# A change to a kernel

A Trainium2 kernel in raw Bass. Each change is traced through the code before it is run; then its result is given, and at the end why.

## The inputs

From the reference program:

~~~python
kernel_name = 'mk_flamingo_gated_d2_seqx_r8_11a623'
~~~

The reference program's inputs, by name, type and shape:

~~~text
x: float32 [16, 128, 128]
ctx_1024: float32 [16, 128, 128]
g_xattn: float32 [2]
g_ffn: float32 [2]
L0_xattn_Wq: float32 [128, 128]
L0_xattn_bq: float32 [128]
L0_xattn_Wk: float32 [128, 128]
L0_xattn_bk: float32 [128]
L0_xattn_Wv: float32 [128, 128]
L0_xattn_bv: float32 [128]
L0_xattn_Wo: float32 [128, 128]
L0_xattn_bo: float32 [128]
L0_ffn_router_w: float32 [128, 8]
L0_ffn_router_b: float32 [8]
L0_ffn_w1: float32 [8, 128, 1024]
L0_ffn_w2: float32 [8, 512, 128]
L1_xattn_w_q: float32 [128, 128]
L1_xattn_w_k: float32 [128, 128]
L1_xattn_w_v: float32 [128, 128]
L1_xattn_w_o: float32 [128, 128]
L1_ffn_W1: float32 [8, 128, 512]
L1_ffn_b1: float32 [8, 512]
L1_ffn_W2: float32 [8, 512, 128]
L1_ffn_b2: float32 [8, 128]
~~~

## The kernel

This version passes the check below. Parts that the changes do not touch are left out, as marked.

~~~python
import numpy as np
import concourse.bass as bass
from concourse import mybir
from contextlib import ExitStack
STOP = "end"
class Chain:
    def __init__(self, eng, sem):
        self.eng, self.sem, self.base, self.k, self.inside = eng, sem, 0, 0, None
    def link(self, ins):
        ins.then_inc(self.sem, 1)
        self.k += 1
        self.eng.wait_ge(self.sem, self.base + self.k)
    def enter(self, i, per):
        self.inside = (self.base + self.k, per)
        self.base, self.k = self.base + self.k + i * per, 0
    def leave(self, turns):
        start, per = self.inside
        assert self.k == per, (self.k, per)
        self.base, self.k, self.inside = start + per * turns, 0, None
class Lin:
    def __init__(self, j, a, b):
        self.j, self.a, self.b = j, a if j is not None else 0, b
    def __add__(self, n):
        return Lin(self.j, self.a, self.b + n)
    def __sub__(self, n):
        return self + -n
    def __mul__(self, n):
        return Lin(self.j, self.a * n, self.b * n)
    def value(self):
        return self.b if self.j is None else self.j * self.a + self.b
def wait(eng, sem, count):
    if isinstance(count, Lin):
        if count.b <= 0:
            assert count.j is None
            return
        count = count.value()
    elif count <= 0:
        return
    eng.wait_ge(sem, count)
FFN = (512, 512)
def build(nc, A, out):
    f32, bf16, i32 = mybir.dt.float32, mybir.dt.bfloat16, mybir.dt.int32
    ALU, ACT, AX = mybir.AluOpType, mybir.ActivationFunctionType, mybir.AxisListType.X
    ds = bass.ds
    NB, T, D = A["x"].shape
    H, HD = 16, 8
    NE = A["rw"].shape[1]
# ... lines 48 to 50 left out
    G, GB = 4, NB // 4
    GT = GB * T
    NTOK = NB * T
    K = NTOK // T + NE - 1
# ... lines 55 to 60 stand in the diff
    HU = H // 2
    NU = 2 * NB
    VW = 32
    ctx = ExitStack()
    def sb(name, shape, dt=f32):
        return ctx.enter_context(nc.sbuf_tensor(name, shape, dt))
    def sem(name):
        return ctx.enter_context(nc.semaphore(name))
    def bc(ap, at, n):
        shape = list(ap.shape)
        return ap.unsqueeze(at).broadcast_to(shape[:at] + [n] + shape[at:])
    def scratch(name, shape, dt=f32):
        return nc.dram_tensor(name, shape, dt, kind="Internal").ap()
    with ctx:
        band_d = scratch("band_d", (NB, 2 * T))
        kstack_d = scratch("kstack_d", (PARTS, PARTS, HD * H, NTOK), bf16)
        qstack_d = scratch("qstack_d", (PARTS, PARTS, HD * H, NTOK), bf16)
        rows_d = {k: scratch(f"rows_{k}_d", (NTOK, D)) for k in "bd"}
        back_d = {k: scratch(f"back_{k}_d", (NTOK + K * T, D)) for k in "bd"}
        b2pair_d = scratch("b2pair_d", (NE, D))
        bank = [ctx.enter_context(nc.psum_tensor(f"bank{i}", [128, 512], f32)) for i in range(4)]
        pairA = ctx.enter_context(nc.psum_tensor("pairA", [128, 2, 512], f32))
        pairB = ctx.enter_context(nc.psum_tensor("pairB", [128, 2, 512], f32))
# ... lines 84 to 87 left out
        ident = sb("ident", [128, 128])
        before = sb("before", [128, 128], bf16)
        onesb = sb("onesb", [128, 128], bf16)
        onesf = sb("onesf", [128, 128])
        onehot_b = sb("onehot_b", [128, NB, NB])
        pick = sb("pick", [PARTS * HU, HU, T], bf16)
        iota_e = sb("iota_e", [128, NE])
        iota_tile = sb("iota_tile", [1, KP])
        iota_p = sb("iota_p", [128, T])
# ... lines 97 to 101 left out
        wq1, wk1, wv1, wo1 = (sb(n, [128, 128]) for n in ("wq1", "wk1", "wv1", "wo1"))
# ... lines 103 to 111 left out
        xn = sb("xn", [128, NB, D])
        ctx_s = sb("ctx_s", [128, NB, D])
        big = sb("big", [128, NB, 128])
        ctxT = sb("ctxT", [128, NTOK])
        vals = sb("vals", [128, NB, D])
        vpad = sb("vpad", [128, 2, H, VW])
        qs = sb("qs", [SK, 2, H, 2 * T], bf16)
        ks = sb("ks", [SK, 2, H, 2 * T], bf16)
# ... lines 120 to 128 left out
        st = sb("st", [128, NB, 6])
        lnv = sb("lnv", [128, 8, NB])
        lni = sb("lni", [128, NB], i32)
        sums = sb("sums", [NB, 2, 128])
# ... lines 133 to 135 left out
        sm = sb("sm", [NB, 5, HD])
        band = sb("band", [NB, 2 * T])
# ... lines 138 to 145 stand in the diff
        ohb = sb("ohb", [128, NB + 1, NE], bf16)
# ... lines 147 to 153 stand in the diff
        maxp = sb("maxp", [128, NB])
        ohp = sb("ohp", [128, NB, T], bf16)
        ohk = sb("ohk", [128, NB, 3, KP], bf16)
        inv = sb("inv", [128, 4, KP])
        inv_i = sb("inv_i", [128, 2, KP], i32)
# ... lines 159 to 165 left out
        S = {}
        def s(name):
            if name not in S:
                S[name] = sem("s_" + name)
            return S[name]
        PE, DV, AC, SP, PO = [], [], [], [], []
        ch = {}
        def chain(eng, name):
# ... lines 174 to 192 stand in the diff
                eng.tensor_scalar(mean, total, 0.5, None, ALU.mult)
                c.link(eng.tensor_tensor(t, diff, diff, ALU.mult))
                c.link(eng.scalar_tensor_tensor(u, t, D / 4.0, var, ALU.mult, ALU.add))
# ... lines 196 to 217 stand in the diff
            eng.dma_start(bqk[:, 1, :], A["bk"]).then_inc(s("w0"), 16)
            eng.dma_start(bo_row[:, :], A["bo"]).then_inc(s("w0"), 16)
            eng.dma_start(bv_col[:, :], A["bv"]).then_inc(s("w0"), 16)
            for n, t in (("wk1", wk1), ("wv1", wv1), ("wq1", wq1), ("wo1", wo1)):
                eng.dma_start(t[:, :], A[n]).then_inc(s("w1"), 16)
            eng.dma_start(rw[:, :], A["rw"]).then_inc(s("w1"), 16)
            eng.dma_start(rb[:, :], A["rb"].broadcast_to((128, NE))).then_inc(s("w1"), 16)
            eng.dma_start(b2a[:, :], A["b2"]).then_inc(s("w1"), 16)
            eng.dma_start(b2b[0:NE - 1, :], A["b2"][1:NE, :]).then_inc(s("w1"), 16)
# ... lines 227 to 232 stand in the diff
            eng.wait_ge(s("gates"), 16)
            eng.activation(tg[:, :], gates[:, :], ACT.Tanh).then_inc(s("tg"), 1)
        AC.append(loads_act)
        def consts(eng):
            eng.memset(ident[:, :], 0.0).then_inc(s("c0"), 1)
# ... lines 238 to 240 left out
            eng.memset(onehot_b[:, :, :], 0.0).then_inc(s("c0"), 1)
            eng.memset(onesf[:, :], 1.0)
            eng.memset(len_row[:, :], float(T))
            eng.wait_ge(s("c0"), 2)
# ... lines 245 to 250 stand in the diff
            eng.iota(iota_tile[:, :], pattern=[[T, KP]], base=0, channel_multiplier=0, allow_small_or_imprecise_dtypes=True)
            eng.iota(iota_p[:, :], pattern=[[1, T]], base=0, channel_multiplier=0, allow_small_or_imprecise_dtypes=True)
# ... lines 253 to 268 left out
            eng.wait_ge(s("w1"), 16 * 9)
            eng.tensor_tensor(b2a[:, :], b2a[:, :], b2b[:, :], ALU.add).then_inc(s("b2pair"), 1)
            eng.wait_ge(s("b2pair"), 1)
# ... lines 272 to 278 stand in the diff
            eng.wait_ge(s("ctx"), 16 * G)
            for g in range(G):
                if g >= 2:
                    eng.wait_ge(s("ctxT"), g - 1)
# ... lines 283 to 288 left out
            eng.wait_ge(s("w0"), 16 * 8)
# ... lines 290 to 299 stand in the diff
                i = eng.transpose(bank[5][:, j * NB:(j + 1) * NB], sums[:, j, :], ident[0:NB, 0:NB])
# ... lines 301 to 307 left out
        def a_act(eng):
# ... lines 309 to 312 left out
            eng.activation(sums[:, 1, :], bank[2][0:NB, 0:D], ACT.Copy).then_inc(s("sums"), 1)
            eng.wait_ge(s("wvop"), 1)
            eng.wait_ge(s("tg"), 1)
            eng.wait_ge(s("w1"), 16 * 9)
# ... lines 317 to 322 stand in the diff
            eng.activation(sumsT[:, :, :], bank[5][:, 0:2 * NB].rearrange("p (j b) -> p j b", j=2), ACT.Copy).then_inc(s("sumsT"), 1)
            eng.wait_ge(s("corr"), 1)
            eng.activation(sm[:, 3, :], sm[:, 0, :], ACT.Exp, bias=sm[:, 2, 0:1], scale=1.0 / (H * T)).then_inc(s("corre"), 1)
        AC.append(a_act)
        def a_dve(eng):
# ... lines 328 to 339 left out
            eng.tensor_scalar(band[:, 2 * T - HD:2 * T - 1], sm[:, 3, 0:HD - 1], sm[:, 4, 1:2], None, ALU.mult).then_inc(s("band"), 1)
# ... lines 341 to 347 stand in the diff
            eng.wait_ge(s("band"), 1)
            eng.dma_start(band_d, band[:, :]).then_inc(s("band_d"), 16)
            eng.wait_ge(s("band_d"), 16)
            src = bass.AP(band_d.tensor, 0, [[1, T], [2 * T, NB], [1, T]])
# ... lines 352 to 396 stand in the diff
                if g >= 2:
# ... lines 398 to 410 stand in the diff
            for g in range(G):
# ... lines 412 to 425 stand in the diff
            eng.dma_start(out.rearrange("b t d -> t b d"), x[:, :, :]).then_inc(s("out"), 16)
            eng.wait_ge(s("out"), 16)
        def done():
            def last(eng):
                eng.wait_ge(s("out"), 16)
# ... lines 431 to 440 left out
        if STOP == "A":
            DV.append(lambda eng: eng.wait_ge(s("x1"), G))
            SP.append(lambda eng: [eng.wait_ge(s("kstack_d"), 16 * G * PARTS)])
            done()
            emit()
            return
# ... lines 447 to 464 stand in the diff
                c.link(eng.tensor_tensor(cnt[:, 0, :], cnt[:, 1, :], cnt[:, 2, :], ALU.add))
                c.link(eng.tensor_scalar(pre[:, 0, 4:4 + NE], cnt[:, 0, :], float(T), None, ALU.mult))
                for n, d in enumerate((1, 2, 4)):
                    c.link(eng.tensor_tensor(pre[:, n + 1, 4:4 + NE], pre[:, n, 4:4 + NE], pre[:, n, 4 - d:4 + NE - d], ALU.add))
                c.link(eng.tensor_tensor(cnt[:, 2, :], pre[:, 3, 4:4 + NE], pre[:, 0, 4:4 + NE], ALU.subtract))
                c.link(eng.tensor_tensor(lw[:, 0, :, :], bank[3][:, 0:NB * NE].rearrange("p (b e) -> p b e", e=NE),
# ... lines 471 to 483 stand in the diff
                c.link(eng.tensor_tensor(up, tile, q, ALU.is_gt))
                c.link(eng.tensor_tensor(tile, tile, up, ALU.subtract))
                c.link(eng.scalar_tensor_tensor(place, tile, -float(T), slot, ALU.mult, ALU.add))
# ... lines 487 to 512 stand in the diff
            def __init__(self, j, k):
# ... lines 514 to 521 left out
        def tiles(step):
            def run(eng):
                for k in range(PEEL):
                    step(eng, Tile(None, k))
                with eng.Fori(0, TURNS) as j:
                    for k in range(PEEL, PEEL + R):
                        step(eng, Tile(j, k))
# ... lines 529 to 539 stand in the diff
                    i = eng.transpose(bank[g % 2][:, j * T:(j + 1) * T], xn[:, g * GB + j, :], ident[:, :])
                i.then_inc(s("xbTp"), 1)
                eng.wait_ge(s("xbT"), g + 1)
# ... lines 543 to 556 left out
        def b_dve(eng):
# ... lines 558 to 561 left out
            eng.tensor_tensor(lw[:, 0, :, :], logit[:, :, :], bc(r16[:, 1, :], 2, NE), ALU.subtract).then_inc(s("shifted"), 1)
            eng.wait_ge(s("consts"), 1)
            c.link(eng.tensor_tensor(oh[:, :, :], logit[:, :, :], bc(r16[:, 1, :], 2, NE), ALU.is_equal))
            c.link(eng.scalar_tensor_tensor(lw[:, 2, :, :], oh[:, :, :], -float(NE), bc(iota_e[:, :], 1, NB), ALU.mult, ALU.add))
# ... lines 566 to 585 stand in the diff
                return t.k * 2 + j, (2 * t.r + j) % R, Lin(t.j, 2, (2 * t.at + j) // R)
            def weights(eng, t):
                for j in range(steps):
                    q, slot, use = ring(t, j)
                    e = eng.value_load(te_i[0:1, j, ds(t.k.value(), 1)], min_val=0, max_val=NE - 1)
                    wait(eng, n["yp"], q - R + 1)
                    eng.dma_start(wring[:, slot, 0:WD], wts[ds(e, 1)].rearrange("a p w -> (a p) w")).then_inc(w_in[slot], 16)
                    if not gated and j == 0:
# ... lines 594 to 600 stand in the diff
            SP.append(sp)
            def turn_over(eng, t):
                wait(eng, n["xT"], t.k)
                wait(eng, xt_in[t.r], (t.turn + 1) * 16)
                eng.transpose(bank[0][:, 0:T], xt[:, t.r, :], ident[:, :]).then_inc(n["xTp"], 1)
            def up(eng, t, j):
                q, slot, use = ring(t, j)
# ... lines 608 to 614 left out
                P = (pairA, pairB)[hb]
# ... lines 616 to 620 left out
            def down(eng, t, j):
                q, slot, use = ring(t, j)
# ... lines 623 to 681 left out
            def dve_step(eng, t):
                if t.first:
                    xT(eng, t)
                for j in range(steps):
                    q, slot, use = ring(t, j)
                    hb = t.bank if gated else j
                    P = (pairA, pairB)[hb]
# ... lines 689 to 713 left out
            def gather(eng, t):
                wait(eng, n["xTp"], t.k - R + 1)
                eng.indirect_dma_start(out=xt[:, t.r, :], out_offset=None, in_=rows_d[tag],
                                       in_offset=bass.IndirectOffsetOnAxis(ap=inv_i[:, 0, t.at:t.at + 1], axis=0)).then_inc(xt_in[t.r], 16)
            def scatter(eng, t):
                wait(eng, n["y"], t.k + 1)
# ... lines 720 to 731 stand in the diff
                    scatter(eng, t)
            PO.append(pool)
            def sp_back(eng):
                for r in range(R):
# ... lines 736 to 751 stand in the diff
            SP.append(lambda eng: [eng.wait_ge(s("kstack_d"), 16 * G * PARTS)])
# ... lines 753 to 762 stand in the diff
                    i = eng.transpose(bank[g % 2][:, j * T:(j + 1) * T], xn[:, g * GB + j, :], ident[:, :])
# ... lines 764 to 770 stand in the diff
        QS = HD ** -0.5
        def q_act(eng):
            for g in range(G):
# ... lines 774 to 796 stand in the diff
        class At:
# ... lines 798 to 800 left out
            def on(self, k):
                return self.j is not None or 0 <= self.lo - k < NU
            def unit(self, k):
                return Lin(self.j, BODY, self.lo - k)
            def batch(self, k):
                return Lin(self.j, BODY // 2, (self.lo - k) // 2)
            def half(self, k):
                return (self.r - k) % 2
            def pair(self, k):
                return ((self.r - k) // 2) % 2
        def units(step):
            def run(eng):
                for r in range(BODY):
                    step(eng, At(None, 0, r))
                with eng.Fori(0, NU // BODY - 1) as j:
                    for r in range(BODY):
                        step(eng, At(j, 1, r))
                for r in range(LAG):
# ... lines 819 to 838 stand in the diff
                slot, off, u = (r // 4) % 2, ((r // 2) % 2) * T, r % 2
# ... lines 840 to 908 left out
        def c_dve(eng):
            c = chain(eng, "dve")
            def step(eng, at):
# ... lines 912 to 923 left out
                if at.r % 2 == 0 and at.on(4):
# ... lines 925 to 929 left out
                    wait(eng, s("rl"), at.batch(2))
                    eng.tensor_tensor(an[:, :].rearrange("p (h c) -> p h c", c=HD), v[:, :, 0:HD], bc(rl[:, :], 2, HD), ALU.mult)\
                       .then_inc(s("an"), 1)
                if at.r % 2 == 0 and at.on(6):
# ... lines 934 to 939 stand in the diff
                c.enter(j, 3 * BODY)
# ... lines 941 to 947 stand in the diff
            eng.wait_ge(s("v"), G)
            def fill(turn, slot):
# ... lines 950 to 959 left out
        if STOP == "C":
            DV.append(lambda eng: eng.wait_ge(s("x3"), NB))
# ... lines 962 to 972 stand in the diff
            c.link(eng.tensor_tensor(d_, c_, b_, ALU.is_gt))
# ... lines 974 to 979 left out
            c.link(eng.tensor_tensor(d_, c_, a_, ALU.is_gt))
# ... lines 981 to 996 stand in the diff
        DV.append(d_add)
# ... lines 998 to 1037 left out
~~~

## The check

Each version is built for the chip and then run in the instruction-level simulator with its race detector on. The run must end, and the outputs must be finite and agree with the reference within bounds. A version can fail by a data race, a semaphore race, a deadlock, NaN or inf, wrong values, a read of memory that it has not written, or a refusal by the build. The simulator fills memory that was never written with NaN and refuses most reads of bytes that still belong to an earlier tile.

## Change 1, to the kernel above

~~~diff
--- before.py
+++ after.py
@@ -55,6 +55,7 @@
     KP = K + 1
     R = 4
     EPS = 1e-5
+    NEWTON = 3
     ROUND = 1.5 * 2.0 ** 23
     PARTS = 3
     SK = PARTS * PARTS * HD
@@ -138,8 +139,10 @@
         wvo = sb("wvo", [128, 128])
         bvo = sb("bvo", [128, 128])
         gt = sb("gt", [128, 2, 512])
-        p1 = sb("p1", [128, PARTS, GT], bf16)
+        parts = sb("parts", [128, G, PARTS, GT], bf16)
         res = sb("res", [128, 2, GT])
+        ohr = sb("ohr", [128, NB, NB])
+        fill_b = sb("fill_b", [128, 512], bf16)
         logit = sb("logit", [128, NB, NE])
         lw = sb("lw", [128, 3, NB, NE])
         oh = sb("oh", [128, NB, NE])
@@ -147,7 +150,6 @@
         r16 = sb("r16", [128, 8, NB])
         cnt = sb("cnt", [128, 3, NE])
         pre = sb("pre", [128, 4, 4 + NE])
-        slot_i = sb("slot_i", [128, NB], i32)
         te_f = sb("te_f", [1, KP, NE])
         te_r = sb("te_r", [1, 3, KP])
         te_i = sb("te_i", [1, 2, KP], i32)
@@ -174,19 +176,15 @@
             if name not in ch:
                 ch[name] = Chain(eng, s("chain_" + name))
             return ch[name]
-        def layernorm(tag, ready):
+        MEAN, RSTD, NMR = (lnv[:, k, :] for k in (6, 3, 7))
+        def stats(eng, b):
+            return eng.bn_stats(st[:, b, :].rearrange("p a d -> p (a d)"), x[:, b, :].rearrange("p a d -> p (a d)"))
+        def rstd(tag, last):
             def dve(eng):
                 c = chain(eng, "dve")
-                with eng.Fori(0, G) as g:
-                    c.enter(g, 1)
-                    ready(eng, g)
-                    for j in range(GB):
-                        i = eng.bn_stats(st[:, ds(g * GB + j, 1), :].rearrange("p a d -> p (a d)"),
-                                         x[:, ds(g * GB + j, 1), :].rearrange("p a d -> p (a d)"))
-                    c.link(i)
-                c.leave(G)
+                last(eng, c)
                 me, mo, ve, vo = (st[:, :, k] for k in (1, 4, 2, 5))
-                diff, total, var, y, t, u, mean = (lnv[:, k, :] for k in range(7))
+                diff, total, var, y, t, u, mean, nmr = (lnv[:, k, :] for k in range(8))
                 eng.tensor_tensor(diff, me, mo, ALU.subtract)
                 eng.tensor_tensor(total, me, mo, ALU.add)
                 c.link(eng.tensor_tensor(var, ve, vo, ALU.add))
@@ -196,22 +194,44 @@
                 c.link(eng.tensor_scalar(var, u, 1.0 / D, EPS, ALU.mult, ALU.add))
                 c.link(eng.tensor_scalar(lni[:, :], var.bitcast(i32), 1, None, ALU.logical_shift_right))
                 c.link(eng.tensor_scalar(y.bitcast(i32), lni[:, :], -1.0, float(0x5F3759DF), ALU.mult, ALU.add))
-                for _ in range(4):
+                for _ in range(NEWTON):
                     c.link(eng.tensor_tensor(t, y, y, ALU.mult))
                     c.link(eng.scalar_tensor_tensor(u, t, -0.5, var, ALU.mult, ALU.mult))
                     c.link(eng.scalar_tensor_tensor(y, u, 1.5, y, ALU.add, ALU.mult))
-                with eng.Fori(0, G) as g:
-                    for j in range(GB):
-                        i = eng.tensor_scalar(xn[:, ds(g * GB + j, 1), :].rearrange("p a d -> p (a d)"),
-                                              x[:, ds(g * GB + j, 1), :].rearrange("p a d -> p (a d)"),
-                                              lnv[:, 6, ds(g * GB + j, 1)], lnv[:, 3, ds(g * GB + j, 1)],
-                                              ALU.subtract, ALU.mult)
-                    i.then_inc(s("xn_" + tag), 1)
-                eng.wait_ge(s("xn_" + tag), G)
+                eng.scalar_tensor_tensor(nmr, mean, -1.0, y, ALU.mult, ALU.mult).then_inc(s("rstd"), 1)
+                eng.wait_ge(s("rstd"), "abcd".index(tag) + 1)
             DV.append(dve)
+        xn_made = {name: 0 for name in "DAP"}
+        def normalise(tag, who):
+            def dve(eng, b):
+                return eng.tensor_scalar(xn[:, b, :], x[:, b, :], MEAN[:, b:b + 1], RSTD[:, b:b + 1], ALU.subtract, ALU.mult)
+            def act(eng, b):
+                return eng.activation(xn[:, b, :], x[:, b, :], ACT.Identity, bias=NMR[:, b:b + 1], scale=RSTD[:, b:b + 1])
+            before_ = dict(xn_made)
+            for queue, name, one in ((DV, "D", dve), (AC, "A", act), (PO, "P", dve)):
+                mine = [j for j in range(GB) if who[j] == name]
+                if not mine:
+                    continue
+                xn_made[name] += G
+                def run(eng, mine=mine, name=name, one=one):
+                    eng.wait_ge(s("rstd"), "abcd".index(tag) + 1)
+                    for g in range(G):
+                        for j in mine:
+                            i = one(eng, g * GB + j)
+                        i.then_inc(s(f"xn{name}"), 1)
+                queue.append(run)
+            def ready(eng, g):
+                for name in sorted(set(who)):
+                    eng.wait_ge(s(f"xn{name}"), before_[name] + g + 1)
+            return ready
+        def warm(eng, bank_, n):
+            for _ in range(n):
+                eng.matmul(bank_, onesb[:, :], fill_b[:, :], start=True, stop=True)
+        def load_x(eng, g):
+            eng.dma_start(x[:, g * GB:(g + 1) * GB, :], A["x"][g * GB:(g + 1) * GB].rearrange("b t d -> t b d")).then_inc(s(f"x_in{g}"), 16)
         def loads_sp(eng):
-            for g in range(G):
-                eng.dma_start(x[:, g * GB:(g + 1) * GB, :], A["x"][g * GB:(g + 1) * GB].rearrange("b t d -> t b d")).then_inc(s("x"), 16)
+            for g in range(G // 2):
+                load_x(eng, g)
             for n, t in (("wv0", wv0), ("wo0", wo0), ("wq0", wq0), ("wk0", wk0)):
                 eng.dma_start(t[:, :], A[n]).then_inc(s("w0"), 16)
             eng.dma_start(bqk[:, 0, :], A["bq"]).then_inc(s("w0"), 16)
@@ -227,6 +247,8 @@
             eng.dma_start(b2b[NE - 1:NE, :], A["b2"][0:1, :]).then_inc(s("w1"), 16)
         SP.append(loads_sp)
         def loads_act(eng):
+            for g in range(G // 2, G):
+                load_x(eng, g)
             eng.dma_start(gates[:, :], A["gates"].broadcast_to((128, 4))).then_inc(s("gates"), 16)
             for g in range(G):
                 eng.dma_start(ctx_s[:, g * GB:(g + 1) * GB, :], A["ctx"][g * GB:(g + 1) * GB].rearrange("b t d -> t b d")).then_inc(s("ctx"), 16)
@@ -245,6 +267,7 @@
             eng.affine_select(out=onehot_b[:, :, :], in_=onehot_b[:, :, :], compare_op=ALU.not_equal, fill=1.0,
                               base=0, pattern=[[1, NB], [-1, NB]], channel_multiplier=0).then_inc(s("onehot"), 1)
             eng.memset(onesb[:, :], 1.0)
+            eng.memset(fill_b[:, :], 0.0).then_inc(s("fill"), 1)
             eng.memset(before[:, :], 1.0)
             eng.memset(pick[:, :, :], 0.0)
             eng.iota(iota_e[:, :], pattern=[[1, NE]], base=0, channel_multiplier=0, allow_small_or_imprecise_dtypes=True)
@@ -272,7 +295,17 @@
             eng.dma_start(b2pair_d, b2a[:, :]).then_inc(s("b2pair_d"), 16)
             eng.wait_ge(s("b2pair_d"), 16)
         PO.append(consts)
-        layernorm("a", lambda eng, g: (eng.wait_ge(s("x"), 16 * G), eng.wait_ge(s("ident"), 1)))
+        def a_stats(eng, c):
+            for b in range(NB):
+                if b % GB == 0:
+                    eng.wait_ge(s(f"x_in{b // GB}"), 16)
+                i = stats(eng, slice(b, b + 1))
+            c.link(i)
+        rstd("a", a_stats)
+        def a_weights(eng):
+            eng.wait_ge(s("onehot"), 1)
+            eng.tensor_tensor(ohr[:, :, :], onehot_b[:, :, :], bc(RSTD, 2, NB), ALU.mult).then_inc(s("ohr"), 1)
+        DV.append(a_weights)
         def a_pe(eng):
             eng.wait_ge(s("ident"), 1)
             eng.wait_ge(s("onehot"), 1)
@@ -290,10 +323,18 @@
             eng.matmul(bank[3][:, 0:128], wv0[:, :], wo0[:, :], start=True, stop=True)
             eng.matmul(bank[3][:, 128:256], bv_col[:, 0:1].broadcast_to((128, 128)), wo0[:, :], start=True, stop=False)
             eng.matmul(bank[3][:, 128:256], onesf[0:1, :], bo_row[:, :], start=False, stop=True).then_inc(s("wvop"), 1)
+            eng.wait_ge(s("ctxT"), G)
+            eng.wait_ge(s("w1"), 16 * 9)
+            for g in range(G):
+                if g == 2:
+                    eng.wait_ge(s("sums"), 1)
+                if g == 3:
+                    eng.wait_ge(s("wvo"), 1)
+                eng.matmul(bank[g], wk1[:, :], ctxT[:, g * GT:(g + 1) * GT], start=True, stop=True).then_inc(s("kproj"), 1)
+            eng.wait_ge(s("ohr"), 1)
             for b in range(NB):
-                if b % GB == 0:
-                    eng.wait_ge(s("xn_a"), b // GB + 1)
-                i = eng.matmul(bank[4][0:NB, 0:D], onehot_b[:, b, :], xn[:, b, :], start=(b == 0), stop=(b == NB - 1))
+                eng.matmul(bank[4][0:NB, 0:D], ohr[:, b, :], x[:, b, :], start=(b == 0), stop=False)
+            i = eng.matmul(bank[4][0:NB, 0:D], NMR, onesf[:, :], start=False, stop=True)
             i.then_inc(s("xsum"), 1)
             eng.wait_ge(s("sums"), 2)
             for j in range(2):
@@ -317,6 +358,9 @@
             eng.activation(wvo[:, :], bank[3][:, 0:128], ACT.Copy, scale=tg[:, 0:1])
             eng.activation(wo1[:, :], wo1[:, :], ACT.Copy, scale=tg[:, 1:2])
             eng.activation(bvo[:, :], bank[3][:, 128:256], ACT.Copy, scale=tg[:, 0:1]).then_inc(s("wvo"), 1)
+            for g in range(G):
+                eng.wait_ge(s("kproj"), g + 1)
+                eng.activation(parts[:, g, 0, :], bank[g], ACT.Copy).then_inc(s("k1"), 1)
             eng.wait_ge(s("xsum"), 1)
             eng.activation(sums[:, 0, :], bank[4][0:NB, 0:D], ACT.Copy).then_inc(s("sums"), 1)
             eng.wait_ge(s("sumsTp"), 1)
@@ -341,7 +385,7 @@
         DV.append(a_dve)
         def a_pool(eng):
             eng.wait_ge(s("wvo"), 1)
-            eng.wait_ge(s("xn_a"), G)
+            eng.wait_ge(s("xsum"), 1)
             eng.tensor_tensor(x[:, :, :], x[:, :, :], bc(bvo[:, :], 1, NB), ALU.add).then_inc(s("xb"), 1)
         PO.append(a_pool)
         def a_sp(eng):
@@ -352,45 +396,31 @@
             for g in range(G):
                 eng.dma_start(big[:, g * GB:(g + 1) * GB, :], src[:, g * GB:(g + 1) * GB, :]).then_inc(s(f"C{g}"), 16)
         SP.append(a_sp)
-        def split(tag, wait_psum, psum, scale, free, done):
-            pass
-        def kv_pe(eng):
-            eng.wait_ge(s("w1"), 16 * 9)
-            for g in range(G):
-                eng.wait_ge(s("ctxT"), G)
-                if g >= 1:
-                    eng.wait_ge(s("kp"), g)
-                eng.matmul(bank[0], wk1[:, :], ctxT[:, g * GT:(g + 1) * GT], start=True, stop=True).then_inc(s("kproj"), 1)
-                if g >= 1:
-                    eng.wait_ge(s("v"), g)
-                for j in range(GB):
-                    i = eng.matmul(bank[1][:, j * 128:(j + 1) * 128], ctxT[:, g * GT + j * T:g * GT + (j + 1) * T], wv1[:, :],
-                                   start=True, stop=True)
-                i.then_inc(s("vproj"), 1)
-        PE.append(kv_pe)
-        def kv_act(eng):
-            for g in range(G):
-                eng.wait_ge(s("kproj"), g + 1)
-                if g >= 1:
-                    eng.wait_ge(s("kstack_d"), 16 * PARTS * g)
-                eng.activation(p1[:, 0, :], bank[0], ACT.Copy).then_inc(s("k1"), 1)
-                eng.wait_ge(s("vproj"), g + 1)
-                eng.activation(vals[:, g * GB:(g + 1) * GB, :],
-                               bank[1].rearrange("p (b d) -> p b d", b=GB), ACT.Copy).then_inc(s("v"), 1)
+        def k_act(eng):
+            for g in range(G):
                 eng.wait_ge(s("kr1"), g + 1)
-                eng.activation(p1[:, 1, :], res[:, 0, :], ACT.Copy).then_inc(s("k2"), 1)
+                eng.activation(parts[:, g, 1, :], res[:, g % 2, :], ACT.Copy).then_inc(s("k2"), 1)
+        AC.append(k_act)
+        def k_dve(eng):
+            def rest(g):
+                eng.wait_ge(s("k2"), g + 1)
+                eng.tensor_tensor(parts[:, g, 2, :], res[:, g % 2, :], parts[:, g, 1, :], ALU.subtract).then_inc(s("kp"), 1)
+            for g in range(G):
+                if g >= 2:
+                    rest(g - 2)
+                    eng.wait_ge(s("kp"), g - 1)
+                eng.wait_ge(s("k1"), g + 1)
+                eng.tensor_tensor(res[:, g % 2, :], bank[g], parts[:, g, 0, :], ALU.subtract).then_inc(s("kr1"), 1)
+            rest(G - 2)
+            rest(G - 1)
+        DV.append(k_dve)
+        def k_sp(eng):
+            for g in range(G):
                 eng.wait_ge(s("kp"), g + 1)
                 for i in range(PARTS):
-                    eng.dma_start(kstack_d[:, i, :, g * GT:(g + 1) * GT].rearrange("j p t -> p j t"), p1[:, :, :])\
+                    eng.dma_start(kstack_d[:, i, :, g * GT:(g + 1) * GT].rearrange("j p t -> p j t"), parts[:, g, :, :])\
                        .then_inc(s("kstack_d"), 16)
-        AC.append(kv_act)
-        def kv_dve(eng):
-            for g in range(G):
-                eng.wait_ge(s("k1"), g + 1)
-                eng.tensor_tensor(res[:, 0, :], bank[0], p1[:, 0, :], ALU.subtract).then_inc(s("kr1"), 1)
-                eng.wait_ge(s("k2"), g + 1)
-                eng.tensor_tensor(p1[:, 2, :], res[:, 0, :], p1[:, 1, :], ALU.subtract).then_inc(s("kp"), 1)
-        DV.append(kv_dve)
+        SP.append(k_sp)
         def ctxmix_pe(eng):
             for g in range(G):
                 eng.wait_ge(s(f"C{g}"), 16)
@@ -398,13 +428,13 @@
                     eng.wait_ge(s("gt"), g - 1)
                 for j in range(GB):
                     b = g * GB + j
-                    i = eng.matmul(bank[2 + g % 2][:, j * T:(j + 1) * T], ctx_s[:, b, :], big[:, b, :], start=True, stop=True)
+                    i = eng.matmul(bank[4 + g % 2][:, j * T:(j + 1) * T], ctx_s[:, b, :], big[:, b, :], start=True, stop=True)
                 i.then_inc(s("gtp"), 1)
                 eng.wait_ge(s("gt"), g + 1)
                 if g >= 2:
                     eng.wait_ge(s("x1"), g - 1)
                 for j in range(GB):
-                    i = eng.matmul(bank[4 + g % 2][:, j * D:(j + 1) * D], gt[:, g % 2, j * T:(j + 1) * T], wvo[:, :], start=True, stop=True)
+                    i = eng.matmul(bank[6 + g % 2][:, j * D:(j + 1) * D], gt[:, g % 2, j * T:(j + 1) * T], wvo[:, :], start=True, stop=True)
                 i.then_inc(s("mix"), 1)
         PE.append(ctxmix_pe)
         def ctxmix_act(eng):
@@ -412,14 +442,18 @@
                 eng.wait_ge(s("gtp"), g + 1)
                 if g >= 2:
                     eng.wait_ge(s("mix"), g - 1)
-                eng.activation(gt[:, g % 2, :], bank[2 + g % 2], ACT.Copy).then_inc(s("gt"), 1)
+                eng.activation(gt[:, g % 2, :], bank[4 + g % 2], ACT.Copy).then_inc(s("gt"), 1)
         AC.append(ctxmix_act)
         def ctxmix_dve(eng):
             eng.wait_ge(s("xb"), 1)
             for g in range(G):
                 eng.wait_ge(s("mix"), g + 1)
                 v = x[:, g * GB:(g + 1) * GB, :].rearrange("p b d -> p (b d)")
-                eng.tensor_tensor(v, bank[4 + g % 2], v, ALU.add).then_inc(s("x1"), 1)
+                eng.tensor_tensor(v, bank[6 + g % 2], v, ALU.add).then_inc(s("x1"), 1)
+                eng.wait_ge(s("x1"), g + 1)
+                for j in range(GB):
+                    i = stats(eng, slice(g * GB + j, g * GB + j + 1))
+            chain(eng, "dve").link(i)
         DV.append(ctxmix_dve)
         def finish(eng):
             eng.wait_ge(s("final"), 1)
@@ -447,18 +481,38 @@
         def nearest(eng, c, dst, src):
             c.link(eng.tensor_scalar(dst, src, ROUND, None, ALU.add))
             c.link(eng.tensor_scalar(dst, dst, -ROUND, None, ALU.add))
-        def route(tag):
+        def values():
+            def v_pe(eng):
+                for g in range(G):
+                    eng.wait_ge(s("xbT"), G)
+                    if g >= 2:
+                        eng.wait_ge(s("v"), g - 1)
+                    for j in range(GB):
+                        i = eng.matmul(bank[g % 2][:, j * 128:(j + 1) * 128], ctxT[:, g * GT + j * T:g * GT + (j + 1) * T], wv1[:, :],
+                                       start=True, stop=True)
+                    i.then_inc(s("vproj"), 1)
+            PE.append(v_pe)
+            def v_act(eng):
+                for g in range(G):
+                    eng.wait_ge(s("vproj"), g + 1)
+                    eng.activation(vals[:, g * GB:(g + 1) * GB, :],
+                                   bank[g % 2].rearrange("p (b d) -> p b d", b=GB), ACT.Copy).then_inc(s("v"), 1)
+            AC.append(v_act)
+        def route(tag, xn_ready, meanwhile=None):
+            nth = "bd".index(tag) + 1
             def pe(eng):
-                eng.wait_ge(s("oh_" + tag), 1)
+                eng.wait_ge(s("oh"), nth)
                 eng.matmul(bank[3][:, 0:(NB + 1) * NE], before[:, :], ohb[:, :, :].rearrange("p b e -> p (b e)"), start=True, stop=False)
                 for b in range(NB):
                     i = eng.matmul(bank[3][:, (b + 1) * NE:(NB + 1) * NE].rearrange("p (b e) -> p b e", e=NE), onesb[:, :],
                                    bc(ohb[:, b, :], 1, NB - b), start=False, stop=(b == NB - 1))
-                i.then_inc(s("rank_" + tag), 1)
+                i.then_inc(s("rank"), 1)
             PE.append(pe)
+            if meanwhile:
+                meanwhile()
             def dve(eng):
                 c = chain(eng, "dve")
-                eng.wait_ge(s("rank_" + tag), 1)
+                eng.wait_ge(s("rank"), nth)
                 c.link(eng.tensor_scalar(cnt[:, 0, :], bank[3][:, NB * NE:(NB + 1) * NE], 1.0 / T, None, ALU.mult))
                 nearest(eng, c, cnt[:, 1, :], cnt[:, 0, :])
                 c.link(eng.tensor_tensor(cnt[:, 2, :], cnt[:, 1, :], cnt[:, 0, :], ALU.is_lt))
@@ -471,13 +525,6 @@
                                          bc(cnt[:, 2, :], 1, NB), ALU.add))
                 c.link(eng.tensor_tensor(lw[:, 1, :, :], lw[:, 0, :, :], oh[:, :, :], ALU.mult))
                 c.link(eng.reduce_sum(r16[:, 0, :], lw[:, 1, :, :], AX))
-                c.link(eng.tensor_tensor(te_f[:, :, :], bc(pre[0:1, 3, 4:4 + NE], 1, KP), bc(iota_tile[:, :], 2, NE), ALU.is_le))
-                c.link(eng.reduce_sum(te_r[:, 0, :], te_f[:, :, :], AX))
-                c.link(eng.tensor_scalar(te_r[:, 1, :], te_r[:, 0, :], float(NE - 1), None, ALU.min))
-                c.link(eng.tensor_scalar(te_r[:, 0, :], te_r[:, 1, :], float(NE - 1), -float(NE), ALU.is_ge, ALU.mult))
-                c.link(eng.scalar_tensor_tensor(te_r[:, 2, :], te_r[:, 1, :], 1.0, te_r[:, 0, :], ALU.add, ALU.add))
-                eng.tensor_copy(te_i[:, 0, :], te_r[:, 1, :])
-                eng.tensor_copy(te_i[:, 1, :], te_r[:, 2, :]).then_inc(s("te_" + tag), 1)
                 slot, q, tile, up, place = (r16[:, k, :] for k in (0, 6, 7, 2, 3))
                 c.link(eng.tensor_scalar(q, slot, 1.0 / T, None, ALU.mult))
                 nearest(eng, c, tile, q)
@@ -487,26 +534,33 @@
                 eng.tensor_tensor(ohp[:, :, :], bc(iota_p[:, :], 1, NB), bc(place, 2, T), ALU.is_equal)
                 c.link(eng.tensor_tensor(ohk[:, :, 0, :], bc(iota_p[:, 0:KP], 1, NB), bc(tile, 2, KP), ALU.is_equal))
                 eng.tensor_scalar(ohk[:, :, 1, :], ohk[:, :, 0, :], part[:, 0:1], None, ALU.mult)
-                eng.tensor_tensor(ohk[:, :, 2, :], ohk[:, :, 0, :], bc(iota_p[:, 0:NB], 2, KP), ALU.mult).then_inc(s("hot_" + tag), 1)
-                eng.wait_ge(s("inv_" + tag), 1)
+                eng.tensor_tensor(ohk[:, :, 2, :], ohk[:, :, 0, :], bc(iota_p[:, 0:NB], 2, KP), ALU.mult).then_inc(s("hot"), 1)
+                c.link(eng.tensor_tensor(te_f[:, :, :], bc(pre[0:1, 3, 4:4 + NE], 1, KP), bc(iota_tile[:, :], 2, NE), ALU.is_le))
+                c.link(eng.reduce_sum(te_r[:, 0, :], te_f[:, :, :], AX))
+                c.link(eng.tensor_scalar(te_r[:, 1, :], te_r[:, 0, :], float(NE - 1), None, ALU.min))
+                c.link(eng.tensor_scalar(te_r[:, 0, :], te_r[:, 1, :], float(NE - 1), -float(NE), ALU.is_ge, ALU.mult))
+                c.link(eng.scalar_tensor_tensor(te_r[:, 2, :], te_r[:, 1, :], 1.0, te_r[:, 0, :], ALU.add, ALU.add))
+                eng.tensor_copy(te_i[:, 0, :], te_r[:, 1, :])
+                eng.tensor_copy(te_i[:, 1, :], te_r[:, 2, :]).then_inc(s("te"), 1)
+                eng.wait_ge(s("inv"), nth)
                 c.link(eng.tensor_copy(inv[:, 0:3, :], bank[4][:, 0:3 * KP].rearrange("p (a k) -> p a k", a=3)))
                 c.link(eng.scalar_tensor_tensor(inv[:, 3, :], inv[:, 2, :], float(T), inv[:, 1, :], ALU.mult, ALU.add))
-                eng.tensor_copy(inv_i[:, 0, :], inv[:, 3, :]).then_inc(s("gather_" + tag), 1)
+                eng.tensor_copy(inv_i[:, 0, :], inv[:, 3, :]).then_inc(s("gather"), 1)
                 c.link(eng.tensor_scalar(inv[:, 1, :], inv[:, 0, :], -1.0, 1.0, ALU.mult, ALU.add))
                 c.link(eng.tensor_tensor(inv[:, 2, :], inv[:, 1, :], spare[:, :], ALU.mult))
-                eng.tensor_tensor(inv_i[:, 1, :], inv[:, 3, :], inv[:, 2, :], ALU.add).then_inc(s("scatter_" + tag), 1)
+                eng.tensor_tensor(inv_i[:, 1, :], inv[:, 3, :], inv[:, 2, :], ALU.add).then_inc(s("scatter"), 1)
             DV.append(dve)
             def pe2(eng):
-                eng.wait_ge(s("hot_" + tag), 1)
+                eng.wait_ge(s("hot"), nth)
                 for b in range(NB):
                     i = eng.matmul(bank[4][:, 0:3 * KP], ohp[:, b, :], ohk[:, b, :, :].rearrange("p a k -> p (a k)"),
                                    start=(b == 0), stop=(b == NB - 1))
-                i.then_inc(s("inv_" + tag), 1)
+                i.then_inc(s("inv"), 1)
             PE.append(pe2)
             def sp(eng):
                 v = rows_d[tag].rearrange("(b t) d -> t b d", t=T)
                 for g in range(G):
-                    eng.wait_ge(s("xn_" + tag), g + 1)
+                    xn_ready(eng, g)
                     eng.dma_start(v[:, g * GB:(g + 1) * GB, :], xn[:, g * GB:(g + 1) * GB, :]).then_inc(s("rows_" + tag), 16)
             SP.append(sp)
         class Tile:
@@ -529,11 +583,11 @@
                 for k in range(PEEL + TURNS * R, K):
                     step(eng, Tile(None, k))
             return run
-        layernorm("b", lambda eng, g: eng.wait_ge(s("x1"), g + 1))
+        rstd("b", lambda eng, c: None)
+        ready_b = normalise("b", "DDAP")
         def b_pe(eng):
-            eng.wait_ge(s("v"), G)
-            for g in range(G):
-                eng.wait_ge(s("xn_b"), g + 1)
+            for g in range(G):
+                ready_b(eng, g)
                 if g >= 2:
                     eng.wait_ge(s("xbT"), g - 1)
                 for j in range(GB):
@@ -566,20 +620,22 @@
             c.link(eng.tensor_reduce(r16[:, 2, :], lw[:, 2, :, :], AX, ALU.min))
             c.link(eng.tensor_scalar(r16[:, 3, :], r16[:, 2, :], float(NE), None, ALU.add))
             c.link(eng.tensor_tensor(oh[:, :, :], bc(iota_e[:, :], 1, NB), bc(r16[:, 3, :], 2, NE), ALU.is_equal))
-            eng.tensor_copy(ohb[:, 0:NB, :], oh[:, :, :]).then_inc(s("oh_b"), 1)
+            eng.tensor_copy(ohb[:, 0:NB, :], oh[:, :, :]).then_inc(s("oh"), 1)
             eng.wait_ge(s("lexp"), 1)
             c.link(eng.reduce_sum(r16[:, 4, :], lw[:, 1, :, :], AX))
             c.link(eng.reciprocal(r16[:, 5, :], r16[:, 4, :]))
             eng.tensor_scalar(maxp[:, :], r16[:, 5, :], tg[:, 2:3], None, ALU.mult)
         DV.append(b_dve)
-        route("b")
+        route("b", ready_b, values)
         def experts(tag, wts, steps):
             gated = steps == 1
+            nth = "bd".index(tag) + 1
             CH = C0 if gated else C1
             UP = 2 * F0 if gated else F1
             WD = W0 if gated else W1
             n = {k: s(f"{k}_{tag}") for k in ("xTp", "xT", "h", "half", "act", "yp", "y")}
-            xt_in, w_in, b2_in, y_out = ([s(f"{k}_{tag}{i}") for i in range(R)] for k in ("xt_in", "w_in", "b2_in", "y_out"))
+            xt_in, w_in, y_out = ([s(f"{k}_{tag}{i}") for i in range(R)] for k in ("xt_in", "w_in", "y_out"))
+            b2_in = [s(f"b2_in{i}") for i in range(R)]
             def ring(t, j):
                 if gated:
                     return t.k, t.r, t.turn
@@ -594,7 +650,7 @@
                         wait(eng, n["y"], t.k - R + 1)
                         eng.dma_start(b2r[:, t.r, :], b2pair_d[ds(e, 1), :].broadcast_to((128, D))).then_inc(b2_in[t.r], 16)
             def sp(eng):
-                eng.wait_ge(s("te_" + tag), 1)
+                eng.wait_ge(s("te"), nth)
                 if not gated:
                     eng.wait_ge(s("b2pair_d"), 16)
                 tiles(weights)(eng)
@@ -720,12 +776,12 @@
                 eng.indirect_dma_start(out=back_d[tag], out_offset=bass.IndirectOffsetOnAxis(ap=inv_i[:, 1, t.at:t.at + 1], axis=0),
                                        in_=ysb[:, t.r, :], in_offset=None).then_inc(y_out[t.r], 16)
             def pool(eng):
-                eng.wait_ge(s("gather_" + tag), 1)
+                eng.wait_ge(s("gather"), nth)
                 eng.wait_ge(s("rows_" + tag), 16 * G)
                 every = [Tile(None, k) for k in range(K)]
                 for t in every[:AHEAD]:
                     gather(eng, t)
-                eng.wait_ge(s("scatter_" + tag), 1)
+                eng.wait_ge(s("scatter"), nth)
                 for t in every:
                     if t.at + AHEAD < K:
                         gather(eng, every[t.at + AHEAD])
@@ -736,16 +792,20 @@
                     eng.wait_ge(y_out[r], 16 * ((K - r + R - 1) // R))
                 v = back_d[tag][0:NTOK, :].rearrange("(b t) d -> t b d", t=T)
                 for g in range(G):
-                    eng.dma_start(ctx_s[:, g * GB:(g + 1) * GB, :], v[:, g * GB:(g + 1) * GB, :]).then_inc(s(f"back_{tag}{g}"), 16)
+                    eng.dma_start(ctx_s[:, g * GB:(g + 1) * GB, :], v[:, g * GB:(g + 1) * GB, :]).then_inc(s(f"back{g}"), 16)
             SP.append(sp_back)
         experts("b", A["wts0"], 1)
         def b_add(eng):
             for b in range(NB):
                 if b % GB == 0:
-                    eng.wait_ge(s(f"back_b{b // GB}"), 16)
+                    eng.wait_ge(s(f"back{b // GB}"), 16)
                 i = eng.scalar_tensor_tensor(x[:, b, :], ctx_s[:, b, :], maxp[:, b:b + 1], x[:, b, :], ALU.mult, ALU.add)
                 if b % GB == GB - 1:
                     i.then_inc(s("x2"), 1)
+                    eng.wait_ge(s("x2"), b // GB + 1)
+                    for j in range(b - GB + 1, b + 1):
+                        i = stats(eng, slice(j, j + 1))
+            chain(eng, "dve").link(i)
         DV.append(b_add)
         if STOP == "B":
             DV.append(lambda eng: eng.wait_ge(s("x2"), G))
@@ -753,10 +813,11 @@
             done()
             emit()
             return
-        layernorm("c", lambda eng, g: eng.wait_ge(s("x2"), g + 1))
+        rstd("c", lambda eng, c: None)
+        ready_c = normalise("c", "DDAP")
         def q_pe(eng):
             for g in range(G):
-                eng.wait_ge(s("xn_c"), g + 1)
+                ready_c(eng, g)
                 if g >= 2:
                     eng.wait_ge(s("xcT"), g - 1)
                 for j in range(GB):
@@ -764,7 +825,7 @@
                 i.then_inc(s("xcTp"), 1)
                 eng.wait_ge(s("xcT"), g + 1)
                 if g >= 2:
-                    eng.wait_ge(s("qp"), g - 1)
+                    eng.wait_ge(s("qr1"), g - 1)
                 eng.matmul(bank[2 + g % 2], wq1[:, :], big[:, g * GB:(g + 1) * GB, :].rearrange("p b t -> p (b t)"), start=True, stop=True)\
                    .then_inc(s("qproj"), 1)
         PE.append(q_pe)
@@ -774,23 +835,18 @@
                 eng.wait_ge(s("xcTp"), g + 1)
                 eng.activation(big[:, g * GB:(g + 1) * GB, :].rearrange("p b t -> p (b t)"), bank[g % 2], ACT.Copy).then_inc(s("xcT"), 1)
                 eng.wait_ge(s("qproj"), g + 1)
-                eng.wait_ge(s("kstack_d"), 16 * PARTS * G)
-                if g >= 1:
-                    eng.wait_ge(s("qstack_d"), 16 * PARTS * g)
-                eng.activation(p1[:, 0, :], bank[2 + g % 2], ACT.Copy, scale=QS).then_inc(s("q1"), 1)
+                eng.activation(parts[:, g, 0, :], bank[2 + g % 2], ACT.Copy, scale=QS).then_inc(s("q1"), 1)
                 eng.wait_ge(s("qr1"), g + 1)
-                eng.activation(p1[:, 1, :], res[:, 0, :], ACT.Copy).then_inc(s("q2"), 1)
-                eng.wait_ge(s("qp"), g + 1)
-                for j in range(PARTS):
-                    eng.dma_start(qstack_d[j, :, :, g * GT:(g + 1) * GT].rearrange("i p t -> p i t"), p1[:, :, :])\
-                       .then_inc(s("qstack_d"), 16)
+                eng.activation(parts[:, g, 1, :], res[:, g % 2, :], ACT.Copy).then_inc(s("q2"), 1)
         AC.append(q_act)
         def q_dve(eng):
             for g in range(G):
                 eng.wait_ge(s("q1"), g + 1)
-                eng.scalar_tensor_tensor(res[:, 0, :], bank[2 + g % 2], QS, p1[:, 0, :], ALU.mult, ALU.subtract).then_inc(s("qr1"), 1)
+                if g >= 2:
+                    eng.wait_ge(s("qp"), g - 1)
+                eng.scalar_tensor_tensor(res[:, g % 2, :], bank[2 + g % 2], QS, parts[:, g, 0, :], ALU.mult, ALU.subtract).then_inc(s("qr1"), 1)
                 eng.wait_ge(s("q2"), g + 1)
-                eng.tensor_tensor(p1[:, 2, :], res[:, 0, :], p1[:, 1, :], ALU.subtract).then_inc(s("qp"), 1)
+                eng.tensor_tensor(parts[:, g, 2, :], res[:, g % 2, :], parts[:, g, 1, :], ALU.subtract).then_inc(s("qp"), 1)
         DV.append(q_dve)
         BODY = 2 * GB
         LAG = 7
@@ -819,20 +875,29 @@
                     step(eng, At(None, NU // BODY, r))
             return run
         def c_sp(eng):
+            def write(g):
+                eng.wait_ge(s("qp"), g + 1)
+                for j in range(PARTS):
+                    eng.dma_start(qstack_d[j, :, :, g * GT:(g + 1) * GT].rearrange("i p t -> p i t"), parts[:, g, :, :])\
+                       .then_inc(s(f"qstack{g}"), 16)
+            def load(pair, t_, d_):
+                v = d_.rearrange("j i (d h) t -> (j i d) h t", h=H)
+                eng.dma_start(t_[:, pair % 2, :, :], v[:, :, pair * 2 * T:(pair + 1) * 2 * T]).then_inc(s(f"qk{pair % 2}"), 16)
             eng.wait_ge(s("kstack_d"), 16 * PARTS * G)
-            def load(turn, slot):
-                pair = turn * 2 + slot
-                if slot == 0:
-                    wait(eng, s("qstack_d"), (turn + 1) * (16 * PARTS))
+            for pair in range(2):
+                load(pair, ks, kstack_d)
+            for g in range(G):
+                write(g)
+                if g == 0:
+                    eng.wait_ge(s("qstack0"), 16 * PARTS)
+                    for pair in range(2):
+                        load(pair, qs, qstack_d)
+            for pair in range(2, NB // 2):
+                if pair % 2 == 0:
+                    eng.wait_ge(s(f"qstack{pair // 2}"), 16 * PARTS)
                 wait(eng, s("ST"), (pair - 1) * 4)
-                for t_, d_ in ((ks, kstack_d), (qs, qstack_d)):
-                    v = d_.rearrange("j i (d h) t -> (j i d) h t", h=H)
-                    eng.dma_start(t_[:, slot, :, :], v[:, :, ds((pair * (2 * T)).value(), 2 * T)]).then_inc(s(f"qk{slot}"), 16)
-            load(Lin(None, 0, 0), 0)
-            load(Lin(None, 0, 0), 1)
-            with eng.Fori(0, G - 1) as j:
-                load(Lin(j, 1, 1), 0)
-                load(Lin(j, 1, 1), 1)
+                load(pair, ks, kstack_d)
+                load(pair, qs, qstack_d)
         SP.append(c_sp)
         def c_pe(eng):
             def heads(r):
@@ -934,6 +999,9 @@
                     wait(eng, s("proj"), at.batch(4))
                     xb = x[:, ds(at.batch(6).value(), 1), :].rearrange("p a d -> p (a d)")
                     eng.tensor_tensor(xb, bank[3][:, T:T + D], xb, ALU.add).then_inc(s("x3"), 1)
+                if at.r % 2 == 1 and at.on(7):
+                    wait(eng, s("x3"), at.batch(7) + 1)
+                    stats(eng, ds(at.batch(7).value(), 1)).then_inc(s("st_d"), 1)
             for r in range(BODY):
                 step(eng, At(None, 0, r))
             with eng.Fori(0, G - 1) as j:
@@ -941,7 +1009,7 @@
                 for r in range(BODY):
                     step(eng, At(j, 1, r))
             c.leave(G - 1)
-            for r in range(LAG):
+            for r in range(LAG + 1):
                 step(eng, At(None, NU // BODY, r))
         DV.append(c_dve)
         def c_pool(eng):
@@ -962,11 +1030,15 @@
             done()
             emit()
             return
-        layernorm("d", lambda eng, g: eng.wait_ge(s("x3"), GB * g + GB))
+        rstd("d", lambda eng, c: eng.wait_ge(s("st_d"), NB))
+        ready_d = normalise("d", "AAAP")
         def d_dve(eng):
             c = chain(eng, "dve")
             a_, b_, c_, d_, e_ = (r16[:, k, :] for k in range(5))
-            c.link(eng.tensor_tensor(a_, xn[:, :, 0], xn[:, :, 1], ALU.add))
+            first = ohr[:, :, 0:2]
+            c.link(eng.tensor_tensor(first, x[:, :, 0:2], bc(MEAN, 2, 2), ALU.subtract))
+            c.link(eng.tensor_tensor(first, first, bc(RSTD, 2, 2), ALU.mult))
+            c.link(eng.tensor_tensor(a_, first[:, :, 0], first[:, :, 1], ALU.add))
             c.link(eng.tensor_scalar(b_, a_, -1.0, None, ALU.mult))
             c.link(eng.tensor_tensor(b_, a_, b_, ALU.max))
             nearest(eng, c, c_, b_)
@@ -981,16 +1053,16 @@
             c.link(eng.tensor_tensor(c_, c_, d_, ALU.subtract))
             c.link(eng.scalar_tensor_tensor(e_, c_, -float(NE), b_, ALU.mult, ALU.add))
             c.link(eng.tensor_tensor(oh[:, :, :], bc(iota_e[:, :], 1, NB), bc(e_, 2, NE), ALU.is_equal))
-            eng.tensor_copy(ohb[:, 0:NB, :], oh[:, :, :]).then_inc(s("oh_d"), 1)
+            eng.tensor_copy(ohb[:, 0:NB, :], oh[:, :, :]).then_inc(s("oh"), 1)
             eng.tensor_scalar(maxp[:, 0:1], tg[:, 3:4], 0.5, None, ALU.mult).then_inc(s("half_gate"), 1)
         DV.append(d_dve)
-        route("d")
+        route("d", ready_d)
         experts("d", A["wts1"], 2)
         def d_add(eng):
             eng.wait_ge(s("half_gate"), 1)
             for b in range(NB):
                 if b % GB == 0:
-                    eng.wait_ge(s(f"back_d{b // GB}"), 16)
+                    eng.wait_ge(s(f"back{b // GB}"), 32)
                 i = eng.scalar_tensor_tensor(x[:, b, :], ctx_s[:, b, :], maxp[:, 0:1], x[:, b, :], ALU.mult, ALU.add)
                 if b % GB == GB - 1:
                     i.then_inc(s("x4"), 1)
~~~

### Trace

1. Hunks, in order.
- `NEWTON = 3`; `p1` becomes `parts` [128, G, PARTS, GT]; `ohr` and `fill_b` are new; `slot_i` goes.
- `layernorm` becomes `stats`, `rstd` and `normalise`, with semaphores `rstd`, `xnD`, `xnA`, `xnP`. `warm` is new. The x loads split over two queues with `x_in{g}`.
- `a_stats` and `a_weights` are new. K projections move into `a_pe`, on banks 0-3. The xn sum is formed from `ohr`, x and `NMR` in bank 4.
- `a_pool` waits on `xsum`. `kv_*` becomes `k_act`, `k_dve`, `k_sp`. ctxmix moves to banks 4-7 and adds stats.
- `values()` (v_pe, v_act on banks 0 and 1) now sits inside `route("b")`. Route semaphores are shared across tags, with `nth`.
- `b_pe` drops its `v` wait. `back{g}` and `b2_in` are shared. Stats follow `b_add`.
- The q path writes `parts`, with its `kstack_d` and `qstack_d` waits removed. `c_sp` writes qstack. `c_dve` adds stats at lag 7. `d_dve` computes its two columns from x.

2. Is the xn sum the same value? `ohr[p,b,c]` is onehot[b,c] times RSTD[p,b], so sixteen matmuls add rstd·x into row b. `matmul(bank[4][0:NB, 0:D], NMR, onesf[:, :], start=False, stop=True)` adds the sum of −mean·rstd. The first matmul has `start=(b == 0)` and there is one group in the bank. `a_pool` overwrites x only after `xsum`. The algebra and the WAR both close.

3. Are the `xn*` counts right across stages? Stage b uses D, A and P with before = 0. Stage c starts at 4 each. Stage d ("AAAP") uses A and P, both with before = 8. `ready` waits for `before_[name] + g + 1`, and `before_` is copied ahead of the increments. The largest wait is 12, which equals the number produced.

4. Three Newton steps: the bit-trick start is off by about 3.4%, then roughly 2e-3, 5e-6 and below fp32 rounding. The dropped fourth step costs nothing visible.

5. Stats in `c_dve`: assuming NB = 16 (it fits G = 4, GB = 4), BODY = 8 and NU = 32. The prologue gives lo = 7, batch 0. The loop gives batches 1 to 12. The tail with r = 1, 3, 5 gives 13, 14, 15. At r = 7, lo − 7 = 32 fails `on(7)`. That is sixteen `st_d` increments, matching `eng.wait_ge(s("st_d"), NB)`. Each stats call first waits `x3 >= batch + 1`. The chain's `3 * BODY` is untouched, since these increments go to `st_d`.

6. K projections on banks 0-3: banks 0 and 1 held ctxT transposes, covered by `wait_ge(s("ctxT"), G)`. Bank 2 is covered by `sums >= 1` and bank 3 by `wvo >= 1`. ACT emits `wvo` before it waits `kproj`, so no cycle arises. In `k_dve`, `res[:, g % 2]` is rewritten at g = 2 only after `rest(0)` and `kp >= 1`. The `corr` matmuls at lines 301-307 are left out, so their bank is not known here.

7. ctxmix: bank 4 was last read by the `sums` copy, for which PE waited `sums >= 2`. Bank 5's reader precedes `corr`, `band` and so `C{g}`. Rotation over two banks is held by `gt` and `x1`. This closes.

8. Shared route and back semaphores: `oh`, `rank`, `hot`, `te`, `inv`, `gather` and `scatter` increment once per stage and are waited at 1, then 2. `back{g}` reaches 16, then 32, and the second DMA is issued after the first was consumed. These counts hold.

9. `values()`: does the work after it respect banks 0 and 1? PE order is `b_pe`, rank matmuls, `v_pe`, `pe2`, then experts. In `v_pe`, g = 0 and 1 wait `xbT >= G`. At g = 2 (bank 0) PE waits `v >= 1`; at g = 3 (bank 1) it waits `v >= 2`. Nothing on PE then waits for `v >= 3` or 4. ACT reads bank 0 for g = 2 through `bank[g % 2].rearrange(...)` and increments `v` to 3.

10. Next writer of bank 0: `turn_over` for tile 0. It waits `n["xT"]` with count t.k = 0, which `wait` skips, then `xt_in`, then runs `eng.transpose(bank[0][:, 0:T], ...)`. Could `xt_in` carry an order after that ACT read? The gather waits `gather`, from DVE after `inv`, from PE's `pe2`, which follows only `v >= 2`. It also waits `rows_b`, from xn, made earlier than v. `lexp` also appears to come from ACT work queued ahead of `v_act`, though its producer is left out. No printed path contains `v >= 3`. Previously `b_pe` opened with `eng.wait_ge(s("v"), G)`; that line is removed. The Trainium skill's page on PSUM states that a TensorE write and a ScalarE read of one bank and quadrant must be kept apart by semaphore. This pair is unordered unless an unprinted expert line waits on `v`, and the base kernel had no need for one there.

11. q path: the old `q_act` had `eng.wait_ge(s("kstack_d"), 16 * PARTS * G)` before touching `p1`. The new one writes `parts[:, g, 0, :]` after only `qproj`. The kstack DMAs issued in `k_sp` read those same bytes. The remaining printed wait is in `c_sp` on SP (the others belong to the STOP branches), and it sends nothing to ACT before `q1`: `c_sp` writes qstack only after `qp`. Does a later SP DMA cover it? Pool waits `rows_b` and DVE waits `back{g}`, both later SP DMAs. The Trainium skill's DMA page grants that an earlier descriptor has finished reading when a later one completes in the same engine's queue, but says completion is not FIFO per issuing engine and that the ordering to rely on is the completion semaphore. By semaphores, the DMA read of `parts` and the ACT write are unordered.

12. `c_sp` itself: `ks` and `qs` refills wait `ST >= (pair − 1) * 4`, and `qstack{g}` is waited at 48 before pairs 2g and 2g+1. For pairs 0 and 1 both slots are free. `q_pe` at g = 2 waits `qr1 >= 1`, the last read of bank 2. These close.

13. Weighing: deadlock was not found, and counts and values agree. Two missing orders remain: ACT's read of bank 0 in `v_act` at g = 2 against PE's first expert transpose, and the kstack DMA reads of `parts` against `q_act`. Timing probably keeps values right, but a detector working on semaphore order should report a race. The bank 0 pair is met first. The remaining doubt lies in the left-out expert lines and in how DMA queues are modelled. The forecast is a data race.

Verdict before the run: it fails with a data race (chance of passing: 17 in 100).

### Result

The version failed with a data race.

~~~text
PsumBankConflict: PSUM bank conflict (core 0): PE WRITE(bank0) and the earlier Activation READ(bank0) both use PSUM bank 0, partitions 0-31, and nothing orders them: the earlier instruction is Activation instruction #43 and engine PE is only synchronized with Activation instructions through #42.
Prior Instruction I-3071 : ACT Activation wait:S[s_vproj]>=3 out=[dt.float32@vals_set+1024:[[2048, 128], [1, 512]]] in=[dt.float32@bank0_set:[[512, 128], [1, 512]], 0, 1, 0] func=ActivationFunctionType.Copy  update:S[s_v]++1
Current Instruction I-279 :  PE Matmult wait:S[s_xt_in_b0]>=16 out=[dt.float32@bank0_set:[[512, 128], [1, 128]]] in=[dt.float32@ident_set:[[128, 128], [1, 128]], dt.float32@xt_set:[[512, 128], [1, 128]]] start_tensor_calc=True stop_tensor_calc=True is_transpose=True tile_size=(128, 128) tile_position=(0, 0)  update:S[s_xTp_b]++1
~~~

## Trying a fix

Step 10 found this pair: Activation #43, `s_vproj` >= 3, reads bank 0, and PE's tile 0 transpose is synchronized only through #42. `v_pe` must end by waiting `v` for `G`, covering bank 1 too. Step 11's `parts` pair needs `q_act` to wait for `kstack_d` again.

~~~diff
--- before.py
+++ after.py
@@ -492,4 +492,5 @@
                                        start=True, stop=True)
                     i.then_inc(s("vproj"), 1)
+                eng.wait_ge(s("v"), G)
             PE.append(v_pe)
             def v_act(eng):
@@ -832,4 +833,5 @@
         QS = HD ** -0.5
         def q_act(eng):
+            eng.wait_ge(s("kstack_d"), 16 * PARTS * G)
             for g in range(G):
                 eng.wait_ge(s("xcTp"), g + 1)
~~~

With `v >= G` on PE, both final value copies precede every later write of banks 0 and 1. ACT needs only `vproj` there, already issued, so no cycle arises. The `kstack_d` total of 192 comes from `k_sp`, whose DMAs need only `kp`, and it now precedes the first rewrite of `parts`. No memory is added. A second fault in the query, attention or second expert stages, none of which the failing run reached, remains the main risk. Chance of passing: 76 in 100.

The patched version passed the check.

The run confirms the `v` wait, which cures the race; the patched version was not run on a chip. It gives up overlap of `pe2` with the last V copies. "`v_pe` must end" is too strong: any PE point after the last V matmuls' `vproj` increment and before tile 0's transpose serves; an earlier one would deadlock, since the last copies wait for `vproj`. "needs `q_act` to wait" is false: a later SP DMA already orders those reads, likely on all 16 engines. That hunk adds unneeded order, and no run tested it alone.

## Why change 1 failed

The deciding rule, that PE and ACT must be ordered on one bank and quadrant, is in the message and in the Trainium skill's PSUM page, which calls overlap a hardware error. Before the change, `b_pe` opened with the wait for all `G` copies, and the V matmuls came earlier, in `kv_pe`.

On a chip the gather chain likely gives the copy time to finish, but nothing guarantees it (not run).

The trace in hindsight. The forecast was right, by the real cause, which steps 9 and 10 decided. One step is false: step 13, "Two missing orders remain"; one remains. For the `parts` pair of step 11, `back{g}` at 16 comes from a later SP DMA over 128 partitions, likely on all 16 engines. Within one queue of one engine a later packet's write comes after an earlier packet's read, so the kstack reads are done before DVE passes that wait, and `q_act` writes `parts` only after that. The "unordered" that ends step 11 holds only when this ring order is left out. Step 10 rested partly on left-out lines: the producer of `lexp`, and whether expert code waits on `v`. The first result settles the latter: no such wait orders this pair.

To carry over. When a producer loop over rotating PSUM banks is moved, check that the last round's reads, which the loop's own `g - 1` waits never cover, are ordered before the next writer of those banks, and list the waits deleted at the old place.
